# A change to a kernel

A Trainium2 kernel in raw Bass. Each change is traced through the code before it is run; then its result is given, and at the end why.

## The inputs

The reference program's inputs, by name, type and shape:

~~~text
x: float32 [8, 1024, 128]
adj: float32 [1024, 1024]
L0_gnn_W1: float32 [256, 128]
L0_gnn_b1: float32 [256]
L0_gnn_g1: float32 [256]
L0_gnn_be1: float32 [256]
L0_gnn_W2: float32 [128, 256]
L0_gnn_b2: float32 [128]
L0_gnn_g2: float32 [128]
L0_gnn_be2: float32 [128]
L1_gnn_W: float32 [128, 128]
L1_gnn_b_lin: float32 [128]
L1_gnn_b: float32 [128]
L2_gnn_W1: float32 [128, 128]
L2_gnn_b1: float32 [128]
L2_gnn_W2: float32 [128, 128]
L2_gnn_b2: float32 [128]
L3_gnn_W: float32 [128, 128]
L3_gnn_a: float32 [256, 1]
~~~

## The kernel

This version passes the check below. Parts that the changes do not touch are left out, as marked.

~~~python
from contextlib import ExitStack, contextmanager
import concourse.bass as bass
from concourse import mybir
ALU = mybir.AluOpType
ACT = mybir.ActivationFunctionType
F32 = mybir.dt.float32
BF16 = mybir.dt.bfloat16
AX_X = mybir.AxisListType.X
P = 128
N = 1024
NT = N // P
RETIRED = []
# ... lines 13 to 21 left out
def load_adjacency(nc, S, adj, tag="0"):
    with semaphore(nc, "adj_loaded" + tag) as adj_loaded, nc.Block() as block:
# ... lines 24 to 29 left out
def build_constants(nc, S):
    with semaphore(nc, "filled") as filled, semaphore(nc, "selected") as selected, nc.Block() as block:
        @block.gpsimd
        def _(pool):
# ... lines 34 to 36 left out
            nc.gpsimd.affine_select(out=S["ident"][:, :], in_=S["ident"][:, :], compare_op=ALU.not_equal, fill=1.0,
                                    base=0, pattern=[[-1, P]], channel_multiplier=1).then_inc(selected, 1)
# ... lines 39 to 41 left out
def clear_reflectors(nc, S):
    with semaphore(nc, "v_cleared") as v_cleared, nc.Block() as block:
# ... lines 44 to 47 left out
def build_laplacian(nc, S, gcn=False):
    A, L, ident = S["adj"], S["L"], S["ident"]
    with ExitStack() as ctx:
        tag = "g" if gcn else "l"
        sem = lambda n: ctx.enter_context(semaphore(nc, tag + n))
        turned = [ctx.enter_context(nc.psum_tensor(f"{tag}lap_turned{k}", [P, 2, 512], F32)) for k in range(2)]
# ... lines 54 to 60 left out
        chain = sem("lap_chain")
# ... lines 62 to 73 left out
                last = nc.tensor.matmul(drow[:, t // 4, (t % 4) * P:(t % 4) * P + P], S["ones"][:, :], dg[:, t, :],
                                        start=True, stop=True)
# ... lines 76 to 86 left out
            def link(ins):
                n[0] += 1
                ins.then_inc(chain, 1)
                dve.wait_ge(chain, n[0])
# ... lines 91 to 128 left out
NB_P = 16
PADC = 3 * NB_P + 16
XC = N + 3 * NB_P + 1
def tridiagonalise(nc, S):
    A, V, ident, ones = S["L"], S["V"], S["ident"], S["ones"]
    dB, eB, hinv = S["dB"], S["eB"], S["hinv"]
    with ExitStack() as ctx:
        sem = lambda n: ctx.enter_context(semaphore(nc, "tri_" + n))
        sb = lambda n, s, d=F32: ctx.enter_context(nc.sbuf_tensor("tri_" + n, s, d))
# ... lines 138 to 143 left out
        pair = sb("pair", [P, NB_P, 2]); inv = sb("inv", [P, 2])
# ... lines 145 to 161 left out
        step_ranges = [range(numbers[i], numbers[j - 1] + 1) for i, j in zip(starts, starts[1:] + [len(numbers)])]
        panel_done, saved, window_ready, turned, turned_copied, prod_ready, updated, start_ready, low_ready, last_ready = map(
# ... lines 164 to 169 left out
        def chunks(b):
            T = NT - b
            return [(m, c0, min(512, T * P - c0)) for m in range(T) for c0 in range(0, T * P, 512)]
        per_chunks = [len(chunks(bd[0])) if k != last_body else 0 for k, bd in enumerate(bodies)]
        count = [bd[2] for bd in bodies]
# ... lines 175 to 181 left out
        def _(pool):
# ... lines 183 to 189 left out
            nc.gpsimd.affine_select(out=low[:, :], in_=low[:, :], compare_op=ALU.is_gt, fill=0.0, base=0,
                                    pattern=[[-1, P]], channel_multiplier=1).then_inc(low_ready, 1)
            for k, (b, it0, cnt, s0, s1) in enumerate(bodies):
                T = NT - b
# ... lines 194 to 211 left out
        def _(pe):
# ... lines 213 to 217 left out
            for k, (b, it0, cnt, s0, s1) in enumerate(bodies):
                T = NT - b
# ... lines 220 to 279 left out
        def _(act):
            act.wait_ge(low_ready, 7)
            for k, (b, it0, cnt, s0, s1) in enumerate(bodies):
                T = NT - b
                with act.Fori(0, cnt) as it:
# ... lines 285 to 294 left out
                    for s in range(s0, s1):
                        r = s - s0
                        act.wait_ge(norm_ready, r + 1)
                        nc.scalar.activation(mu[:, :], sigma, ACT.Sqrt, bias=tiny[:, :]).then_inc(root_ready, 1)
                        act.wait_ge(s4_ready, r + 1)
                        nc.scalar.activation(sM[:, b:NT], half_M[:, s, 0:T], ACT.Copy, scale=s4[:, s:s + 1]).then_inc(sM_ready, 1)
                        act.wait_ge(xm_ready, r + 1)
                        act.wait_ge(inv_ready, r + 1)
                        nc.scalar.activation(vm[:, b:NT], xm[:, b:NT], ACT.Copy, scale=inv[:, 1:2]).then_inc(vm_ready, 1)
                    act.wait_ge(panel_done, pn + 1)
                    W = s1 - s0
                    j0 = i0 + (s0 - 1)
                    nc.scalar.activation(V[:, b:NT, bass.ds(j0, W)], A[:, b:NT, N + s0:N + s1], ACT.Copy).then_inc(saved, 1)
                    nc.scalar.activation(eB[:, bass.ds(j0, W)], eS[:, s0:s1], ACT.Copy, scale=2.0).then_inc(saved, 1)
                    nc.scalar.activation(hinv[:, bass.ds(j0, W)], tauS[:, s0:s1], ACT.Copy).then_inc(saved, 1)
                    nc.scalar.activation(DS[:, bass.ds(i0 + s0, W)], dS[:, s0:s1], ACT.Copy).then_inc(saved, 1)
                    if k != last_body:
                        act.wait_ge(turned, pn * 2 + 1)
# ... lines 313 to 317 left out
        def _(dve):
            V_ = nc.vector
# ... lines 320 to 330 left out
            for k, (b, it0, cnt, s0, s1) in enumerate(bodies):
                T = NT - b
                act_t = slice(b, NT)
                with dve.Fori(0, cnt) as it:
                    pn = it + panels_before[k]
                    links = 0
                    def mark(ins):
                        nonlocal links
                        links += 1
                        ins.then_inc(chain, 1)
                        return links
                    def after(m):
                        dve.wait_ge(chain, m)
                    dve.wait_ge(window_ready, pn + 1)
                    for s in range(s0, s1):
                        r = s - s0
                        X = xcol(b); H_ = Hw[:, s, 0:T]; z = zS[:, s, 0:T]
                        c3 = lambda a: a[:, b * 2 * NB_P:b * 2 * NB_P + T * 2 * s].rearrange("p (t f s) -> p t f s", f=2, s=s)
                        spread = lambda a: a.rearrange("p (f s) -> p f s", f=2)[:, :, 0:s].unsqueeze(1).broadcast_to([P, T, 2, s])
# ... lines 350 to 354 left out
                        V_.tensor_tensor_reduce(out=x2[:, act_t], in0=X, in1=X, scale=1.0, scalar=0.0, op0=ALU.mult, op1=ALU.add,
                                                accum_out=part[:, 0:1]).then_inc(norm_part, 1)
# ... lines 357 to 362 left out
                        kk = mark(V_.reciprocal(rt[:, :], mu[:, :]))
                        ins = V_.tensor_scalar(f1, pivot(s)[:, 1:2], pivot(s)[:, 1:2], sigma, ALU.mult, ALU.is_lt)
# ... lines 365 to 368 left out
                        else:
                            ins.then_inc(Bn_ready, 1)
                        after(kk)
                        kk = mark(V_.scalar_tensor_tensor(out=S2[:, :], in0=rt[:, :], scalar=sigma, in1=mu[:, :], op0=ALU.mult, op1=ALU.add))
# ... lines 373 to 376 left out
                        kk = mark(V_.scalar_tensor_tensor(out=pair[:, s, :], in0=S2[:, :].broadcast_to([P, 2]), scalar=sg[:, :], in1=pivot(s), op0=ALU.mult, op1=ALU.add))
                        if s:
                            dve.wait_ge(coefs_ready, r + 1 if s0 else r)
                            k_c = mark(V_.tensor_tensor(c3(prodc), v_w(b)[:, :, :, 0:s], spread(coefs), ALU.mult))
                        after(kk)
                        V_.reciprocal(inv[:, :], pair[:, s, :]).then_inc(inv_ready, 1)
                        if s:
                            after(k_b)
                            V_.tensor_tensor(BnS[:, s, 0:T], Cw[:, act_t, s], rowsum[:, act_t], ALU.add).then_inc(Bn_ready, 1)
                            after(k_c)
                            k_c = mark(V_.tensor_reduce(corr[:, act_t], c3(prodc), mybir.AxisListType.XY, ALU.add))
# ... lines 388 to 391 left out
                        k_t = mark(V_.scalar_tensor_tensor(out=gx[:, act_t], in0=X, scalar=inv[:, 0:1], in1=H_, op0=ALU.mult, op1=ALU.add))
                        k_t = turn()
                        after(k_t)
                        if s:
                            k_t = mark(V_.tensor_tensor(tm, trc, corr[:, act_t], ALU.add))
                            after(k_t)
                        dve.wait_ge(s4_ready, r + 1)
                        V_.scalar_tensor_tensor(out=x3[:, act_t], in0=tm, scalar=c4, in1=gx[:, act_t], op0=ALU.mult, op1=ALU.mult,
                                                accum_out=kp[:, 0:1]).then_inc(kappa_part, 1)
                        dve.wait_ge(sM_ready, r + 1)
                        kk = mark(V_.tensor_tensor(qa[:, act_t], tm, sM[:, act_t], ALU.mult))
                        dve.wait_ge(pool_step, 3 * r + 3)
                        V_.scalar_tensor_tensor(out=z, in0=tm, scalar=c4, in1=fB[:, act_t], op0=ALU.mult, op1=ALU.add).then_inc(z_ready, 1)
                        after(kk)
                        kk = mark(V_.tensor_tensor(q[:, act_t], qa[:, act_t], Bc[:, act_t], ALU.add))
                        dve.wait_ge(vm_ready, r + 1)
                        dve.wait_ge(kappa_ready, r + 1)
                        after(kk)
                        V_.scalar_tensor_tensor(out=X, in0=vm[:, act_t], scalar=kappa(s), in1=q[:, act_t], op0=ALU.mult, op1=ALU.subtract).then_inc(x_ready, 1)
                        dve.wait_ge(v_ready, r + 1)
                        dve.wait_ge(c_ready, r + 1)
                        V_.scalar_tensor_tensor(out=wcol(b, s), in0=vcol(b, s), scalar=c_sum, in1=z, op0=ALU.mult, op1=ALU.subtract).then_inc(w_ready, 1)
# ... lines 414 to 416 left out
                    kk = mark(V_.tensor_tensor(eS[:, s0:s1], pair[:, s0:s1, 1], fl[:, s0:s1], ALU.mult))
                    mark(V_.tensor_tensor(dq[:, f0:s1], zS[:, f0:s1, 0], BnS[:, f0:s1, 0], ALU.subtract))
                    if s0 == 0:
                        mark(V_.tensor_tensor(dq[:, 0:1], zS[:, 0, 0:1], Cw[:, b, 0:1], ALU.subtract))
                    kd = mark(V_.tensor_tensor(tauS[:, s0:s1], pair[:, s0:s1, 1], s4[:, s0:s1], ALU.mult))
                    after(kk)
                    kk = mark(V_.tensor_tensor(eS[:, s0:s1], pivots, eS[:, s0:s1], ALU.subtract))
                    after(kd)
                    V_.scalar_tensor_tensor(out=dS[:, s0:s1], in0=kappas, scalar=2.0, in1=dq[:, s0:s1], op0=ALU.mult, op1=ALU.subtract).then_inc(panel_done, 1)
                    if k == last_body:
                        continue
# ... lines 428 to 439 stand in the diff
                        V_.tensor_tensor(a, a, ring[i % 4][:, 0:w], ALU.add).then_inc(updated, 1)
                    dve.wait_ge(saved, pn * 4 + 5)
            b = NT - 1
            L_ = NB_P - 1
            c3 = prodb[:, 0:2 * L_].rearrange("p (f s) -> p f s", f=2)
            dve.wait_ge(rows_ready, L_)
            dve.wait_ge(x_ready, L_)
            dve.wait_ge(w_ready, L_)
            dve.wait_ge(saved, 4 * sum(count) + 1)
            V_.tensor_tensor(c3, v_w(b)[:, 0, :, 0:L_], rows.rearrange("p (f s) -> p f s", f=2)[:, :, 0:L_], ALU.mult).then_inc(last_ready, 1)
# ... lines 450 to 453 left out
            V_.scalar_tensor_tensor(out=part[:, 0:1], in0=A[:, b, XC:XC + 1], scalar=2.0, in1=ident[:, P - 1:P], op0=ALU.mult, op1=ALU.mult)
            dve.wait_ge(last_ready, 3)
            V_.tensor_tensor(DS[:, :].rearrange("p (t m) -> p t m", m=P), DS[:, :].rearrange("p (t m) -> p t m", m=P), ident[:, :].unsqueeze(1).broadcast_to([P, NT, P]),
# ... lines 457 to 468 left out
def norm_relu(nc, S, tag):
    x, h = S["x"], S["h"]
    with ExitStack() as ctx:
        sem = lambda n: ctx.enter_context(semaphore(nc, f"ln{tag}_" + n))
        sb = lambda n, s: ctx.enter_context(nc.sbuf_tensor(f"ln{tag}_" + n, s, F32))
        tot = sb("tot", [P, GR]); mean = sb("mean", [P, GR]); ss = sb("ss", [P, GR]); var = sb("var", [P, GR])
        root = sb("root", [P, GR]); inv = sb("inv", [P, GR]); sq = sb("sq", [P, 2, NT, D])
        chain, centred, squared, summed, var_ready, root_ready = map(
            sem, ("chain", "centred", "squared", "summed", "var_ready", "root_ready"))
        block = ctx.enter_context(nc.Block())
        bc = lambda a, k=D: a.unsqueeze(2).broadcast_to([P, a.shape[1], k])
# ... lines 480 to 489 left out
        def _(dve):
            V = nc.vector
            n = [0]
            def link(ins):
                n[0] += 1
                ins.then_inc(chain, 1)
                dve.wait_ge(chain, n[0])
            link(V.reduce_sum(tot[:, :], x[:, :, :], axis=AX_X))
            link(V.tensor_scalar(mean[:, :], tot[:, :], 1.0 / D, None, ALU.mult))
            def square_sum(b):
                dve.wait_ge(squared, b + 1)
                V.reduce_sum(ss[:, b * NT:(b + 1) * NT], sq[:, b % 2, :, :], axis=AX_X).then_inc(summed, 1)
            for b in range(NB):
                g = slice(b * NT, (b + 1) * NT)
                V.tensor_tensor(h[:, g, :], x[:, g, :], bc(mean[:, g]), ALU.subtract).then_inc(centred, 1)
# ... lines 505 to 519 left out
def load_rows(nc, S, x):
    with semaphore(nc, "x_loaded") as x_loaded, nc.Block() as block:
# ... lines 522 to 526 left out
def store_rows(nc, S, out):
    with semaphore(nc, "out_stored") as out_stored, nc.Block() as block:
# ... lines 529 to 533 left out
def gcn_layer(nc, S, prm):
    x, h, aT = S["x"], S["h"], S["aT"]
    F2, CH, NC = 2, 512, 2 * NB
    with ExitStack() as ctx:
        sem = lambda n: ctx.enter_context(semaphore(nc, "gcn_" + n))
        sb = lambda n, s: ctx.enter_context(nc.sbuf_tensor("gcn_" + n, s, F32))
# ... lines 540 to 547 left out
        (loaded, w_turned, w_ready, hb_ready, agg_done, agg_copied, z_done, z_copied, z_stat, chain, var_ready, root_ready,
         aff_ready, relu_done, o_done, o_copied, y_done, t_done, t_added) = map(sem, (
# ... lines 550 to 562 left out
        def _(pool):
            pool.sem_inc(agg_done, 2)
            with pool.Fori(0, NB) as b:
                pool.wait_ge(agg_done, 2 * b + 2)
                nc.gpsimd.tensor_copy(hb[:, :, :], h[:, bass.ds(b * NT, NT), :]).then_inc(hb_ready, 1)
# ... lines 568 to 571 left out
                nc.tensor.transpose(psT[0][:, f, :], w1[:, f, :], S["ident"][:, :]).then_inc(w_turned, 1)
                nc.tensor.transpose(psT[0][:, 2 + f, :], w2[:, f * P:(f + 1) * P], S["ident"][:, :]).then_inc(w_turned, 1)
# ... lines 574 to 598 left out
                    last = nc.tensor.transpose(psT[i % 2][:, s, :], z[:, 0, i * CH + s * P:i * CH + (s + 1) * P], S["ident"][:, :])
# ... lines 600 to 604 left out
        def _(act):
# ... lines 606 to 608 left out
            with act.Fori(0, NB) as b:
# ... lines 610 to 613 left out
                for c in range(2):
                    for f in range(F2):
                        act.wait_ge(z_done, 4 * b + (2 * c + f + 5))
                        nc.scalar.activation(z[:, f, bass.ds(b * N + c * CH, CH)], psZ[2 * c + f][:, :], ACT.Identity,
                                             bias=vec[:, 0, f:f + 1]).then_inc(z_copied, 1)
# ... lines 619 to 638 left out
            def link(ins):
                n[0] += 1
                ins.then_inc(chain, 1)
                dve.wait_ge(chain, n[0])
# ... lines 643 to 678 left out
def attention_layer(nc, S, prm, dot):
    x, h, adj, ident = S["x"], S["h"], S["adj"], S["ident"]
    tag = "dot_" if dot else "gat_"
    T = NT
    with ExitStack() as ctx:
        sem = lambda n: ctx.enter_context(semaphore(nc, tag + n))
        sb = lambda n, s: ctx.enter_context(nc.sbuf_tensor(tag + n, s, F32))
# ... lines 686 to 807 left out
        def _(dve):
# ... lines 809 to 813 left out
                V.tensor_scalar(rep[:, :], S["ones"][:, :], cols[:, 1:2], None, ALU.mult).then_inc(rep_ready, 1)
                V.tensor_scalar(adj[:, :, :], adj[:, :, :], 0.0, -1e30, ALU.is_equal, ALU.mult).then_inc(chain, 1)
            dve.wait_ge(chain, 1)
            LINKS = 4 * T if dot else 4 * T
            with dve.Fori(0, NB) as b:
                k = [1]
                def link(ins):
                    k[0] += 1
                    ins.then_inc(chain, 1)
                    dve.wait_ge(chain, b * LINKS + k[0])
# ... lines 824 to 831 left out
                def process(t):
# ... lines 833 to 842 left out
                    else:
# ... lines 844 to 848 left out
                        V.tensor_tensor_reduce(out=st, in0=m[:, :], in1=adj[:, t, :], scale=1.0, scalar=-3e38, op0=ALU.add, op1=ALU.max,
                                               accum_out=mx[:, t:t + 1]).then_inc(z_read, 1)
# ... lines 851 to 867 left out
def spectral_layer(nc, S, prm):
    x, h, U, UT = S["x"], S["h"], S["U"], S["UT"]
    with ExitStack() as ctx:
        sem = lambda n: ctx.enter_context(semaphore(nc, "spec_" + n))
        sb = lambda n, s: ctx.enter_context(nc.sbuf_tensor("spec_" + n, s, F32))
# ... lines 873 to 947 left out
def turn_matrix(nc, S, src, dst, tag):
    with ExitStack() as ctx:
# ... lines 950 to 959 left out
                    last = nc.tensor.transpose(pst[t % 4][:, s // 4, (s % 4) * P:(s % 4 + 1) * P], src[:, s, t * P:(t + 1) * P], S["ident"][:, :])
                last.then_inc(done, 1)
        @block.scalar
        def _(act):
            for t in range(0, NT, 2):
                act.wait_ge(done, t + 1)
                nc.scalar.activation(dst[:, t, :], flat(pst[t % 4][:, :, :]), ACT.Copy).then_inc(copied[0], 1)
# ... lines 967 to 971 left out
def back_transform(nc, S):
    V_, U = S["V"], S["U"]
    with ExitStack() as ctx:
        sem = lambda n: ctx.enter_context(semaphore(nc, "bt_" + n))
        sb = lambda n, s: ctx.enter_context(nc.sbuf_tensor("bt_" + n, s, F32))
# ... lines 977 to 981 left out
        rooted, scaled, gram_done, tri_ready, chain, mm, cp, vt_done, vt_copied, c_done, c_copied, u_done, u_sub, sel = (sem(k) for k in names)
        ident = S["ident"]
# ... lines 984 to 1032 left out
        def _(pool):
            for b in range(NT):
                nc.gpsimd.tensor_copy(one[:, b, :], ident[:, :]).then_inc(sel, 1)
            pool.wait_ge(chain, 1)
            nc.gpsimd.affine_select(out=lowP[:, 0, :, :], in_=inv[:, 1, :, :], compare_op=ALU.is_gt, fill=0.0, base=0,
                                    pattern=[[0, NT], [-1, P]], channel_multiplier=1).then_inc(tri_ready, 1)
            nc.gpsimd.affine_select(out=upN[:, 0, :, :], in_=inv[:, 1, :, :], compare_op=ALU.is_gt, fill=0.0, base=0,
                                    pattern=[[0, NT], [1, P]], channel_multiplier=-1).then_inc(tri_ready, 1)
        @block.scalar
        def _(act):
            nc.scalar.activation(root[:, :], S["hinv"][:, :], ACT.Sqrt).then_inc(rooted, 1)
            for i, b in enumerate(reversed(range(NT))):
                act.wait_ge(vt_done, i + 1)
                nc.scalar.activation(vT[:, i % 2, b * P:N], flat(psG[0][:, :, :])[:, b * P:N], ACT.Copy).then_inc(vt_copied, 1)
        @block.vector
        def _(dve):
# ... lines 1049 to 1052 left out
            V.reciprocal(c1[:, :], c1[:, :]).then_inc(rooted, 1)
# ... lines 1054 to 1060 left out
            V.tensor_tensor(V_[:, :, :], V_[:, :, :], root[:, :].unsqueeze(1).broadcast_to([P, NT, N]), ALU.mult).then_inc(scaled, 1)
# ... lines 1062 to 1065 left out
            V.tensor_tensor(inv[:, 0, :, :], one[:, :, :], lowP[:, 0, :, :], ALU.subtract).then_inc(tri_ready, 1)
# ... lines 1067 to 1071 left out
                V.tensor_copy(upN[:, 1 - a, :, :], v3(psG[1])).then_inc(cp, 1)
                dve.wait_ge(mm, 2 * r + 2)
                V.tensor_copy(inv[:, 1 - a, :, :], v3(psG[2])).then_inc(cp, 1)
            n = 0
            for i, b in enumerate(reversed(range(NT))):
                dve.wait_ge(c_done, 2 * i + 1)
                V.tensor_copy(c1[:, :], flat(psG[1][:, :, :])).then_inc(c_copied, 1)
                dve.wait_ge(c_done, 2 * i + 2)
                V.tensor_copy(c2[:, :], flat(psG[1][:, :, :])).then_inc(c_copied, 1)
                for k, t in enumerate(range(b, NT)):
                    n += 1
# ... lines 1083 to 1169 stand in the diff
            link(V.memset(ne2p[:, :], 0.0))
            link(V.scalar_tensor_tensor(out=ne2p[:, 1:N], in0=nep[:, 1:N], scalar=-1.0, in1=nep[:, 1:N], op0=ALU.mult, op1=ALU.mult))
            link(V.tensor_copy(dH[0:HP, :], dB[0:HP, 0:M]))
            link(V.tensor_copy(dH[HP:P, ::-1], dB[HP:P, M:N]))
            link(V.tensor_copy(ne2H[0:HP, :], ne2p[0:HP, 0:M]))
# ... lines 1175 to 1181 stand in the diff
            link(V.tensor_tensor(a2[:, :], a1[:, 0:N], a1[:, 1:N + 1], ALU.add))
            link(V.tensor_tensor(a1[:, 0:N], dB[:, :], a2[:, :], ALU.add))
            link(V.tensor_reduce(bd[:, 0:1], a1[:, 0:N], AX_X, ALU.max))
            link(V.tensor_tensor(a1[:, 0:N], dB[:, :], a2[:, :], ALU.subtract))
# ... lines 1186 to 1233 stand in the diff
                link(V.scalar_tensor_tensor(out=u[:, :], in0=mid[:, 0, :], scalar=ne2p[:, M:M + 1], in1=seq[:, 0, 0, :], op0=ALU.mult, op1=ALU.mult))
                link(V.tensor_tensor(mid[:, 3, :], mid[:, 1, :], mid[:, 2, :], ALU.mult))
                V.tensor_tensor(mid[:, 3, :], mid[:, 3, :], u[:, :], ALU.add).then_inc(middle_ready, 1)
                dve.wait_ge(signs_ready, q + 1)
# ... lines 1238 to 1252 stand in the diff
    dB, nep, ne2p, lam, Y = S["dB"], S["nep"], S["ne2p"], S["lam"], S["Y"]
    with ExitStack() as ctx:
        sem = lambda n: ctx.enter_context(semaphore(nc, "vec_" + n))
        sb = lambda n, s, d=F32: ctx.enter_context(nc.sbuf_tensor("vec_" + n, s, d))
        rF = S["rF"]; rB = S["rB"]
        q = sb("q", [P, 4, NT]); g1 = sb("g1", [P, N]); g2 = sb("g2", [P, N]); C = sb("C", [P, N + 1]); b = sb("b", [P, N]); f = sb("f", [P, N])
        mn = sb("mn", [P, NT]); nn = sb("nn", [P, NT]); gk = sb("gk", [P, NT]); t8 = sb("t8", [P, NT]); root = sb("root", [P, NT])
        UN = 32
        fixed = lambda i: f[:, i * UN * NT:(i + 1) * UN * NT].rearrange("p (s t) -> p s t", t=NT)
        dF, dT, pF, pT = (fixed(i) for i in range(4)); eF = sb("eF", [P, UN]); eT = sb("eT", [P, UN])
        chain, norm_ready, root_ready = map(sem, ("chain", "norm_ready", "root_ready"))
# ... lines 1264 to 1273 left out
        def _(dve):
            n = [0]
            def link(ins):
                n[0] += 1
                ins.then_inc(chain, 1)
                dve.wait_ge(chain, n[0])
# ... lines 1280 to 1283 left out
            for rnd in range(2):
                link(V.memset(pF[:, UN - 1, :], 0.0)); link(V.memset(pT[:, 0, :], 0.0))
                for t in range(NT):
                    link(V.tensor_scalar(Y[:, t, :], dB[:, :], lam[:, t:t + 1], None, ALU.subtract))
                with dve.Fori(0, N // UN) as it:
                    i0 = it * UN
                    j0 = it * (-UN) + (N - UN)
                    k = 0
                    def step(ins):
                        nonlocal k
                        k += 1
                        ins.then_inc(chain, 1)
                        dve.wait_ge(chain, it * (6 * UN + 6) + (n[0] + k - 1))
                    rows = lambda arr, i: arr[:, :, bass.ds(i, UN)].rearrange("p t s -> p s t")
                    step(V.tensor_copy(dF[:, :, :], rows(Y, i0)))
                    step(V.tensor_copy(eF[:, :], ne2p[:, bass.ds(i0, UN)]))
                    step(V.tensor_copy(dT[:, :, :], rows(Y, j0)))
# ... lines 1301 to 1419 left out
def program(nc, x, adj, prm, out):
    RETIRED.clear()
    with ExitStack() as ctx:
        sb = lambda n, s, d=F32: ctx.enter_context(nc.sbuf_tensor(n, s, d))
        mat = lambda n, k=N: nc.sbuf_tensor(n, [P, NT, k], F32)
        S = {"ident": sb("ident", [P, P]), "ident16": sb("ident16", [P, P], BF16), "ones": sb("ones", [P, P]), "deg": sb("deg", [P, NT]),
             "x": sb("x", [P, GR, D])}
# ... lines 1427 to 1500 left out
~~~

## The check

Each version is built for the chip and then run in the instruction-level simulator with its race detector on. The run must end, and the outputs must be finite and agree with the reference within bounds. A version can fail by a data race, a semaphore race, a deadlock, NaN or inf, wrong values, a read of memory that it has not written, or a refusal by the build. The simulator fills memory that was never written with NaN and refuses most reads of bytes that still belong to an earlier tile.

## Change 1, to the kernel above

~~~diff
--- before.py
+++ after.py
@@ -428,12 +428,12 @@
                     after(kk)
                     dve.wait_ge(x_ready, s1 - s0)
                     dve.wait_ge(turned, pn * 2 + 2)
-                    for numbers_ in step_ranges:
-                        dve.sem_clear(numbers_)
                     for h in range((T + 3) // 4):
                         w = min(4, T - 4 * h) * P
                         last = V_.tensor_copy(PTb[:, (b + 4 * h) * P:(b + 4 * h) * P + w], ring[2 + h][0:2 * NB_P, 0:w])
                     last.then_inc(turned_copied, 1)
+                    for numbers_ in step_ranges:
+                        dve.sem_clear(numbers_)
                     for i, (m, c0, w) in enumerate(chunks(b)):
                         dve.wait_ge(prod_ready, it * per_chunks[k] + (chunks_before[k] + i + 1))
                         a = A[:, b + m, b * P + c0:b * P + c0 + w]
@@ -1083,87 +1083,120 @@
                     dve.wait_ge(u_done, n)
                     V.tensor_tensor(U[:, t, :], U[:, t, :], flat(psG[2 + k % 2][:, :, :]), ALU.subtract).then_inc(u_sub, 1)
             dve.wait_ge(u_sub, n)
-PASSES = 7
+REFINE = 3
 PTS = 7
 GRP = 8
+PACK = 8
 KEEP = 1e-20
+I32 = mybir.dt.int32
 def eigenvalues(nc, S):
     dB, eB, nep, ne2p, lam, ident = S["dB"], S["eB"], S["nep"], S["ne2p"], S["lam"], S["ident"]
     HP = P // 2
     M = N // 2
     B = 2 * NT
     W = B * PTS
+    HW = W // 2
     NG = M // GRP
+    GRID = HP * W
+    ROWS = 4
+    FILLS = HP // ROWS
+    NPASS = REFINE + 1
     with ExitStack() as ctx:
         sem = lambda n: ctx.enter_context(semaphore(nc, "ev_" + n))
         sb = lambda n, s, d=F32: ctx.enter_context(nc.sbuf_tensor("ev_" + n, s, d))
-        a1 = sb("a1", [P, N + 1]); a2 = sb("a2", [P, N]); bd = sb("bound", [P, 4]); width = sb("width", [P, PASSES + 1])
-        frac = sb("frac", [P, B, PTS]); kth = sb("kth", [P, B]); x = sb("x", [P, B, PTS]); lo = sb("lo", [P, B])
+        a1 = sb("a1", [P, N + 1]); a2 = sb("a2", [P, N]); bd = sb("bound", [P, 4]); width = sb("width", [P, NPASS + 1])
+        frac = sb("frac", [P, B, PTS]); grid = sb("grid", [P, W]); kth = sb("kth", [P, B]); kth8 = sb("kth8", [P, NT]); kbias = sb("kbias", [P, NT])
+        x = sb("x", [P, B, PTS]); lo = sb("lo", [P, B]); base = sb("base", [P, 1])
         dH = sb("dH", [P, M]); ne2H = sb("ne2H", [P, M])
-        dG = sb("dG", [P, 8 * GRP]); ne2G = sb("ne2G", [P, 8 * GRP])
-        seq = sb("seq", [P, 2, GRP + 2, W]); sgn = sb("sgn", [P, 2, GRP + 1, W]); prod = sb("prod", [P, GRP, W]); acc = sb("acc", [P, GRP, W])
-        u = sb("u", [P, W]); mx = sb("mx", [P, W]); same = sb("same", [P, W]); ge = sb("ge", [P, B, PTS]); nb = sb("nb", [P, B])
-        swap = sb("swap", [P, P]); fold = sb("fold", [P, P]); top = sb("top", [P, 1]); bottom = sb("bottom", [P, 1])
+        dG = sb("dG", [P, PACK * GRP]); ne2G = sb("ne2G", [P, PACK * GRP])
+        seq = sb("seq", [P, 2, GRP + 2, W]); sgn = sb("sgn", [P, 2, GRP + 1, W], BF16); prod = sb("prod", [P, 2, GRP, W], BF16)
+        u = sb("u", [P, W]); mx = sb("mx", [P, W]); um = sb("um", [P, W], BF16); none = sb("none", [P, GRP // 2 * W], BF16)
+        Sg = sb("Sg", [P, W]); ge = sb("ge", [P, B, PTS]); nb = sb("nb", [P, B])
+        swap = sb("swap", [P, P]); fold16 = sb("fold16", [P, P], BF16); top = sb("top", [P, 1]); bottom = sb("bottom", [P, 1])
         mid = sb("mid", [P, 4, W]); ms = sb("mid_sign", [P, 4, W])
+        below = sb("below", [P, NT, FILLS]); idx = sb("idx", [P, NT]); idx2 = sb("idx2", [P, NT]); flat1 = sb("flat1", [P, ROWS * W]); junkV = sb("junkV", [P, ROWS * W]); junkA = sb("junkA", [P, ROWS * W])
         other = ctx.enter_context(nc.psum_tensor("ev_other", [P, 512], F32))[:, 0:2 * W].rearrange("p (s w) -> p s w", s=2)
-        total = ctx.enter_context(nc.psum_tensor("ev_total", [P, 512], F32))[:, 0:W]
+        agree = ctx.enter_context(nc.psum_tensor("ev_agree", [P, 512], F32))[:, 0:GRP // 2 * W]
+        turned = ctx.enter_context(nc.psum_tensor("ev_turned", [P, 512], F32))[:, 0:NT]
+        spread = [ctx.enter_context(nc.psum_tensor(f"ev_spread{k}", [P, 512], F32))[:, 0:ROWS * W] for k in range(4)]
         dummy = sb("dummy", [P, 2])
-        chain, tables, sgn_done, sgn_free, counted, cleared, swapped, middle_ready, signs_ready, folded, halves_counted = map(
-            sem, ("chain", "tables", "sgn_done", "sgn_free", "counted", "cleared", "swapped", "middle_ready", "signs_ready",
-                  "folded", "halves_counted"))
+        setup, chain, tables, seq_ready, sgn_done, prod_ready, counted, ends_ready, swapped, middle_ready, signs_ready, halves_ready, folded, grid_ready, \
+            spread_ready, compared, idx_ready, idx_swapped, row_done = map(
+                sem, ("setup", "chain", "tables", "seq_ready", "sgn_done", "prod_ready", "counted", "ends_ready", "swapped", "middle_ready", "signs_ready",
+                      "halves_ready", "folded", "grid_ready", "spread_ready", "compared", "idx_ready", "idx_swapped", "row_done"))
         block = ctx.enter_context(nc.Block())
-        LINKS = 2 * GRP + 4
-        HEAD, TAIL = 31, 15
-        PACK = 8
-        first = [HEAD + q * (NG // PACK * (PACK * LINKS + 2) + TAIL) for q in range(PASSES)]
+        halves = (slice(0, HW), slice(HW, W))
         @block.gpsimd
         def _(pool):
-            nc.gpsimd.memset(dummy[:, 0:1], 0.0).then_inc(sgn_free, 2)
             nc.gpsimd.iota(frac[:, :, :], pattern=[[0, B], [1, PTS]], base=1, channel_multiplier=0,
                            allow_small_or_imprecise_dtypes=True).then_inc(tables, 1)
             nc.gpsimd.iota(kth[:, :], pattern=[[P, B]], base=-N, channel_multiplier=2,
                            allow_small_or_imprecise_dtypes=True).then_inc(tables, 1)
-            for q in range(PASSES):
-                if q:
-                    pool.wait_ge(cleared, q)
-                base = q * (1 + 2 * NG)
-                nc.gpsimd.memset(acc[:, :, :], 0.0).then_inc(counted, 1)
-                with pool.Fori(0, NG // 2) as pair:
-                    g = pair * 2
-                    for z in range(2):
-                        pool.wait_ge(sgn_done, g + (q * NG + z + 2))
-                        pool.wait_ge(counted, 2 * g + (base + 2 * z + 1))
-                        nc.gpsimd.tensor_tensor(prod[:, :, :], sgn[:, z, 0:GRP, :], sgn[:, z, 1:GRP + 1, :], ALU.mult).then_inc(counted, 1)
-                        pool.wait_ge(counted, 2 * g + (base + 2 * z + 2))
-                        nc.gpsimd.tensor_tensor(acc[:, :, :], acc[:, :, :], prod[:, :, :], ALU.add).then_inc(counted, 1)
-                        nc.gpsimd.memset(dummy[:, 0:1], 0.0).then_inc(sgn_free, 1)
+            nc.gpsimd.iota(kth8[:, :], pattern=[[2 * P, NT]], base=-N, channel_multiplier=2,
+                           allow_small_or_imprecise_dtypes=True).then_inc(tables, 1)
+            nc.gpsimd.iota(grid[:, :], pattern=[[1, W]], base=1, channel_multiplier=W,
+                           allow_small_or_imprecise_dtypes=True).then_inc(tables, 1)
+            nc.gpsimd.memset(none[:, :], 0.0).then_inc(tables, 1)
+            nc.gpsimd.memset(flat1[:, :], 1.0).then_inc(tables, 1)
         @block.scalar
         def _(act):
-            nc.scalar.activation(dummy[:, 1:2], S["ones"][:, 0:1], ACT.Copy).then_inc(sgn_done, 1)
-            for q in range(PASSES):
+            nc.scalar.activation(dummy[:, 1:2], S["ones"][:, 0:1], ACT.Sign).then_inc(sgn_done, 1)
+            for q in range(NPASS):
                 with act.Fori(0, NG // PACK) as it:
-                    g = it * PACK
                     for y in range(PACK):
-                        z = y % 2
-                        act.wait_ge(chain, it * (PACK * LINKS + 2) + (first[q] + 2 + y * LINKS + 2 * GRP))
-                        act.wait_ge(sgn_free, g + (q * NG + y + 1))
-                        nc.scalar.activation(sgn[:, z, :, :], seq[:, z, 1:GRP + 2, :], ACT.Sign).then_inc(sgn_done, 1)
+                        g = it * PACK + (q * NG + y)
+                        act.wait_ge(seq_ready, g + 1)
+                        act.wait_ge(prod_ready, it * PACK + (q * (NG + 1) + y + 1))
+                        nc.scalar.activation(sgn[:, y % 2, :, :], seq[:, y % 2, 1:GRP + 2, :], ACT.Sign).then_inc(sgn_done, 1)
                 act.wait_ge(middle_ready, q + 1)
                 nc.scalar.activation(ms[:, :, :], mid[:, :, :], ACT.Sign).then_inc(signs_ready, 1)
+                if q == 0:
+                    act.wait_ge(grid_ready, 1)
+                    for c in range(1, FILLS, 2):
+                        act.wait_ge(spread_ready, c + 1)
+                        for t in range(NT):
+                            nc.scalar.activation(junkA[:, :], spread[c % 4], ACT.Sign, bias=kbias[:, t:t + 1], scale=-1.0, accum_out=below[:, t, c:c + 1]).then_inc(row_done, 1)
+                            act.wait_ge(row_done, c // 2 * NT + t + 1)
+                        nc.scalar.copy(dummy[:, 1:2], kbias[:, 0:1]).then_inc(compared, 1)
         @block.tensor
         def _(pe):
-            for q in range(PASSES):
-                pe.wait_ge(chain, first[q] + (NG // PACK) * (PACK * LINKS + 2))
+            pe.wait_ge(tables, 6)
+            for q in range(NPASS):
+                def count(z):
+                    for h in range(2):
+                        last = nc.tensor.matmul(agree, fold16[:, :], prod[:, z, h * (GRP // 2):(h + 1) * (GRP // 2), :].rearrange("p s w -> p (s w)"),
+                                                start=False, stop=False, skip_group_check=True)
+                    last.then_inc(counted, 1)
+                pe.wait_ge(prod_ready, q * (NG + 1) + 2)
+                nc.tensor.matmul(agree, fold16[:, :], none[:, :], start=True, stop=False, skip_group_check=True)
+                with pe.Fori(0, NG // PACK) as it:
+                    for y in range(PACK):
+                        pe.wait_ge(prod_ready, it * PACK + (q * (NG + 1) + y + 2))
+                        count(y % 2)
+                pe.wait_ge(prod_ready, (q + 1) * (NG + 1) + 1)
+                count(NG % 2)
+                pe.wait_ge(ends_ready, q + 1)
                 nc.tensor.matmul(other, swap[:, :], seq[:, 0, 0:2, :], start=True, stop=True).then_inc(swapped, 1)
-                pe.wait_ge(halves_counted, q + 1)
-                nc.tensor.matmul(total, fold[:, :], same[:, :], start=True, stop=True).then_inc(folded, 1)
+                pe.wait_ge(halves_ready, q + 1)
+                nc.tensor.matmul(agree[:, 0:W], fold16[:, :], um[:, :], start=False, stop=True, skip_group_check=True).then_inc(folded, 1)
+                if q == 0:
+                    pe.wait_ge(grid_ready, 1)
+                    for c in range(FILLS):
+                        if c >= 4:
+                            pe.wait_ge(compared, c - 3 + (c - 3) % 2)
+                        for r in range(ROWS):
+                            i = c * ROWS + r
+                            last = nc.tensor.matmul(spread[c % 4][:, r * W:(r + 1) * W], ident[:, i:i + 1].broadcast_to([P, P]), Sg[:, :], start=True, stop=True)
+                        last.then_inc(spread_ready, 1)
+                    pe.wait_ge(idx_ready, 1)
+                    nc.tensor.matmul(turned, swap[:, :], idx[:, :], start=True, stop=True).then_inc(idx_swapped, 1)
         @block.vector
         def _(dve):
             n = [0]
             def link(ins):
                 n[0] += 1
-                ins.then_inc(chain, 1)
-                dve.wait_ge(chain, n[0])
+                ins.then_inc(setup, 1)
+                dve.wait_ge(setup, n[0])
             V = nc.vector
             link(V.memset(nep[:, :], 0.0))
             link(V.tensor_scalar(nep[:, 1:N], eB[:, 0:N - 1], -1.0, None, ALU.mult))
@@ -1175,7 +1208,7 @@
             link(V.tensor_copy(ne2H[HP:P, ::-1], ne2p[HP:P, M + 1:N + 1]))
             link(V.tensor_copy(swap[:, 0:HP], ident[:, HP:P]))
             link(V.tensor_copy(swap[:, HP:P], ident[:, 0:HP]))
-            link(V.tensor_tensor(fold[:, :], ident[:, :], swap[:, :], ALU.add))
+            link(V.tensor_tensor(fold16[:, :], ident[:, :], swap[:, :], ALU.add))
             link(V.reduce_sum(top[:, :], ident[:, 0:HP], axis=AX_X))
             link(V.tensor_scalar(bottom[:, :], top[:, :], -1.0, None, ALU.add))
             link(V.scalar_tensor_tensor(out=a1[:, :], in0=nep[:, :], scalar=-1.0, in1=nep[:, :], op0=ALU.mult, op1=ALU.max))
@@ -1186,48 +1219,76 @@
             link(V.tensor_reduce(bd[:, 1:2], a1[:, 0:N], AX_X, ALU.min))
             link(V.tensor_tensor(bd[:, 2:3], bd[:, 0:1], bd[:, 1:2], ALU.subtract))
             link(V.tensor_scalar(bd[:, 3:4], bd[:, 2:3], 1e-3, 1e-6, ALU.mult, ALU.add))
-            link(V.tensor_tensor(bd[:, 1:2], bd[:, 1:2], bd[:, 3:4], ALU.subtract))
+            link(V.tensor_tensor(base[:, :], bd[:, 1:2], bd[:, 3:4], ALU.subtract))
             link(V.scalar_tensor_tensor(out=width[:, 0:1], in0=bd[:, 3:4], scalar=2.0, in1=bd[:, 2:3], op0=ALU.mult, op1=ALU.add))
-            dve.wait_ge(tables, 2)
+            dve.wait_ge(tables, 6)
             link(V.scalar_tensor_tensor(out=kth[:, :], in0=bottom[:, :].broadcast_to([P, B]), scalar=float(P), in1=kth[:, :],
                                         op0=ALU.mult, op1=ALU.add))
-            link(V.memset(lo[:, :], 0.0))
-            link(V.tensor_scalar(lo[:, :], lo[:, :], bd[:, 1:2], None, ALU.add))
-            assert n[0] == HEAD - 5, n
-            for q in range(PASSES):
-                link(V.tensor_scalar(width[:, q + 1:q + 2], width[:, q:q + 1], 1.0 / (PTS + 1), None, ALU.mult))
-                link(V.tensor_scalar(x[:, :, :], frac[:, :, :], width[:, q + 1:q + 2], None, ALU.mult))
-                link(V.tensor_tensor(x[:, :, :], x[:, :, :], lo[:, :].unsqueeze(2).broadcast_to([P, B, PTS]), ALU.add))
-                xw = x[:, :, :].rearrange("p t m -> p (t m)")
+            link(V.scalar_tensor_tensor(out=grid[:, :], in0=bottom[:, :].broadcast_to([P, W]), scalar=float(GRID), in1=grid[:, :],
+                                        op0=ALU.mult, op1=ALU.add))
+            link(V.tensor_scalar(kbias[:, :], kth8[:, :], 0.5, None, ALU.add))
+            V.memset(prod[:, :, :, :], 0.0).then_inc(prod_ready, 1)
+            V.memset(um[:, :], 0.0).then_inc(counted, 2)
+            xw = x[:, :, :].rearrange("p t m -> p (t m)")
+            for q in range(NPASS):
+                if q == 0:
+                    link(V.tensor_scalar(width[:, 1:2], width[:, 0:1], 1.0 / (GRID + 1), None, ALU.mult))
+                    link(V.tensor_scalar(xw, grid[:, :], width[:, 1:2], base[:, :], ALU.mult, ALU.add))
+                else:
+                    link(V.tensor_scalar(width[:, q + 1:q + 2], width[:, q:q + 1], 1.0 / (PTS + 1), None, ALU.mult))
+                    link(V.tensor_scalar(x[:, :, :], frac[:, :, :], width[:, q + 1:q + 2], None, ALU.mult))
+                    link(V.tensor_tensor(x[:, :, :], x[:, :, :], lo[:, :].unsqueeze(2).broadcast_to([P, B, PTS]), ALU.add))
                 link(V.memset(seq[:, 0, 0, :], 0.0))
                 link(V.memset(seq[:, 0, 1, :], 1.0))
-                assert n[0] == first[q], (n, first)
+                link(V.memset(sgn[:, 1, :, :], 0.0))
                 with dve.Fori(0, NG // PACK) as it:
-                    g = it * PACK
                     k = 0
-                    def step(ins):
+                    def mark(ins):
                         nonlocal k
                         k += 1
                         ins.then_inc(chain, 1)
-                        dve.wait_ge(chain, it * (PACK * LINKS + 2) + (n[0] + k))
-                    step(V.tensor_copy(dG[:, :], dH[:, bass.ds(it * (PACK * GRP), PACK * GRP)]))
-                    step(V.tensor_copy(ne2G[:, :], ne2H[:, bass.ds(it * (PACK * GRP), PACK * GRP)]))
+                        return k
+                    def after(m):
+                        dve.wait_ge(chain, m)
+                    mark(V.tensor_copy(dG[:, :], dH[:, bass.ds(it * (PACK * GRP), PACK * GRP)]))
+                    kk = mark(V.tensor_copy(ne2G[:, :], ne2H[:, bass.ds(it * (PACK * GRP), PACK * GRP)]))
+                    ready = [kk, kk]
                     for y in range(PACK):
                         z = y % 2
                         for s in range(GRP):
                             i = y * GRP + s
-                            step(V.scalar_tensor_tensor(out=u[:, :], in0=xw, scalar=dG[:, i:i + 1], in1=seq[:, z, s + 1, :],
-                                                        op0=ALU.subtract, op1=ALU.mult))
-                            step(V.scalar_tensor_tensor(out=seq[:, z, s + 2, :], in0=seq[:, z, s, :], scalar=ne2G[:, i:i + 1], in1=u[:, :],
-                                                        op0=ALU.mult, op1=ALU.add))
-                        step(V.tensor_reduce(mx[:, :], seq[:, z, GRP:GRP + 2, :].rearrange("p s w -> p w s"), AX_X, ALU.max,
-                                             apply_absolute_value=True))
-                        step(V.tensor_scalar(mx[:, :], mx[:, :], 1e-36, None, ALU.max))
-                        step(V.reciprocal(mx[:, :], mx[:, :]))
-                        dve.wait_ge(sgn_done, g + (q * NG + y + 1))
-                        step(V.tensor_tensor(seq[:, 1 - z, 0:2, :], seq[:, z, GRP:GRP + 2, :],
-                                             mx[:, :].unsqueeze(1).broadcast_to([P, 2, W]), ALU.mult))
-                n[0] += (NG // PACK) * (PACK * LINKS + 2)
+                            ku = [0, 0]
+                            for c, h in enumerate(halves):
+                                after(ready[c])
+                                ku[c] = mark(V.scalar_tensor_tensor(out=u[:, h], in0=xw[:, h], scalar=dG[:, i:i + 1], in1=seq[:, z, s + 1, h],
+                                                                    op0=ALU.subtract, op1=ALU.mult))
+                            for c, h in enumerate(halves):
+                                after(ku[c])
+                                ins = V.scalar_tensor_tensor(out=seq[:, z, s + 2, h], in0=seq[:, z, s, h], scalar=ne2G[:, i:i + 1], in1=u[:, h],
+                                                             op0=ALU.mult, op1=ALU.add)
+                                ready[c] = mark(ins)
+                            if s == 3:
+                                dve.wait_ge(sgn_done, it * PACK + (q * NG + y + 1))
+                                dve.wait_ge(counted, it * PACK + (q * (NG + 1) + y + 1))
+                                V.tensor_tensor(prod[:, z, :, :], sgn[:, 1 - z, 0:GRP, :], sgn[:, 1 - z, 1:GRP + 1, :], ALU.mult).then_inc(prod_ready, 1)
+                        kr = [0, 0]
+                        for c, h in enumerate(halves):
+                            after(ready[c])
+                            ins = V.tensor_reduce(mx[:, h], seq[:, z, GRP:GRP + 2, h].rearrange("p s w -> p w s"), AX_X, ALU.max, apply_absolute_value=True)
+                            kr[c] = mark(ins)
+                        V.memset(dummy[:, 0:1], 0.0).then_inc(seq_ready, 1)
+                        for c, h in enumerate(halves):
+                            after(kr[c])
+                            kr[c] = mark(V.tensor_scalar(mx[:, h].bitcast(I32), mx[:, h].bitcast(I32), 0x7F800000, 0x7F000000, ALU.bitwise_and, ALU.bitwise_xor))
+                        for c, h in enumerate(halves):
+                            after(kr[c])
+                            ready[c] = mark(V.tensor_tensor(seq[:, 1 - z, 0:2, h], seq[:, z, GRP:GRP + 2, h], mx[:, h].unsqueeze(1).broadcast_to([P, 2, HW]), ALU.mult))
+                    after(max(ready))
+                    dve.sem_clear(range(chain.num, chain.num + 1))
+                dve.wait_ge(sgn_done, (q + 1) * NG + 1)
+                V.memset(dummy[:, 0:1], 0.0).then_inc(ends_ready, 1)
+                dve.wait_ge(counted, (q + 1) * (NG + 1))
+                V.tensor_tensor(prod[:, NG % 2, :, :], sgn[:, 1, 0:GRP, :], sgn[:, 1, 1:GRP + 1, :], ALU.mult).then_inc(prod_ready, 1)
                 dve.wait_ge(swapped, q + 1)
                 link(V.tensor_copy(mid[:, 0:2, :], other))
                 link(V.tensor_copy(mid[:, 2, :], seq[:, 0, 1, :]))
@@ -1238,15 +1299,34 @@
                 link(V.tensor_tensor(u[:, :], ms[:, 3, :], ms[:, 2, :], ALU.mult))
                 link(V.tensor_tensor(u[:, :], u[:, :], ms[:, 1, :], ALU.subtract))
                 link(V.tensor_tensor(u[:, :], u[:, :], ms[:, 0, :], ALU.mult))
-                dve.wait_ge(counted, (q + 1) * (1 + 2 * NG))
-                V.tensor_reduce(same[:, :], acc[:, :, :].rearrange("p s w -> p w s"), AX_X, ALU.add).then_inc(cleared, 1)
-                dve.wait_ge(cleared, q + 1)
-                V.scalar_tensor_tensor(out=same[:, :], in0=u[:, :], scalar=top[:, :], in1=same[:, :], op0=ALU.mult, op1=ALU.add).then_inc(halves_counted, 1)
+                V.tensor_scalar(um[:, :], u[:, :], top[:, :], None, ALU.mult).then_inc(halves_ready, 1)
                 dve.wait_ge(folded, q + 1)
-                link(V.tensor_tensor(ge[:, :, :], total.rearrange("p (b m) -> p b m", b=B), kth[:, :].unsqueeze(2).broadcast_to([P, B, PTS]), ALU.is_le))
-                link(V.reduce_sum(nb[:, :], ge[:, :, :], axis=AX_X))
-                link(V.scalar_tensor_tensor(out=lo[:, :], in0=nb[:, :], scalar=width[:, q + 1:q + 2], in1=lo[:, :], op0=ALU.mult, op1=ALU.add))
-            link(V.tensor_scalar(width[:, 0:1], width[:, PASSES:PASSES + 1], 0.5, None, ALU.mult))
+                total = V.tensor_reduce(Sg[:, :], agree.rearrange("p (s w) -> p w s", w=W), AX_X, ALU.add)
+                if q:
+                    link(total)
+                    link(V.tensor_tensor(ge[:, :, :], Sg[:, :].rearrange("p (b m) -> p b m", b=B), kth[:, :].unsqueeze(2).broadcast_to([P, B, PTS]), ALU.is_le))
+                    link(V.reduce_sum(nb[:, :], ge[:, :, :], axis=AX_X))
+                    link(V.scalar_tensor_tensor(out=lo[:, :], in0=nb[:, :], scalar=width[:, q + 1:q + 2], in1=lo[:, :], op0=ALU.mult, op1=ALU.add))
+                    continue
+                total.then_inc(grid_ready, 1)
+                for c in range(0, FILLS, 2):
+                    dve.wait_ge(spread_ready, c + 1)
+                    for t in range(NT):
+                        link(V.scalar_tensor_tensor(out=junkV[:, :], in0=spread[c % 4], scalar=kth8[:, t:t + 1], in1=flat1[:, :], op0=ALU.is_le, op1=ALU.mult,
+                                                    accum_out=below[:, t, c:c + 1]))
+                    V.memset(dummy[:, 0:1], 0.0).then_inc(compared, 1)
+                dve.wait_ge(compared, FILLS)
+                link(V.reduce_sum(idx[:, :], below[:, :, 0:FILLS:2], axis=AX_X))
+                link(V.reduce_sum(idx2[:, :], below[:, :, 1:FILLS:2], axis=AX_X))
+                link(V.tensor_scalar(idx2[:, :], idx2[:, :], float(ROWS * W * FILLS // 2), 0.5, ALU.add, ALU.mult))
+                V.tensor_tensor(idx[:, :], idx[:, :], idx2[:, :], ALU.add).then_inc(idx_ready, 1)
+                dve.wait_ge(idx_swapped, 1)
+                dve.wait_ge(idx_ready, 1)
+                for rows_, even, odd in ((slice(0, HP), idx, turned), (slice(HP, P), turned, idx)):
+                    V.tensor_copy(lo[rows_, 0:B:2], even[rows_, :])
+                    link(V.tensor_copy(lo[rows_, 1:B:2], odd[rows_, :]))
+                link(V.tensor_scalar(lo[:, :], lo[:, :], width[:, 1:2], base[:, :], ALU.mult, ALU.add))
+            link(V.tensor_scalar(width[:, 0:1], width[:, NPASS:NPASS + 1], 0.5, None, ALU.mult))
             link(V.tensor_scalar(lam[0:HP, :], lo[0:HP, 0:B:2], width[0:HP, 0:1], None, ALU.add))
             link(V.tensor_scalar(lam[HP:P, :], lo[HP:P, 1:B:2], width[HP:P, 0:1], None, ALU.add))
 def eigenvectors(nc, S):
~~~

### Trace

1. The hunks, in order.
- `tridiagonalise`: the `sem_clear` of `step_ranges` moves behind the `PTb` copies and `turned_copied`.
- `eigenvalues` head: new tiles, bf16 `sgn`/`prod`/`um`/`none`/`fold16`, PSUM `agree`, `turned`, four `spread`, 19 semaphores. GpSimd only fills tables. ScalarE waits on `seq_ready` and `prod_ready`. PE counts into `agree` and fills `spread`. `link` moves to `setup`.
- `fold` becomes `fold16`.
- VectorE loop: two column halves, `prod` on VectorE, bitwise rescale, `chain` cleared per trip.
- Tail: `um`, `Sg`, grid comparison, `compared`, `idx`, `lo`.

2. Sizes. B=16, W=112, HW=56, NG=64, GRID=7168, FILLS=16, NPASS=4. `agree` and each `spread` use 448 fp32 columns, inside 512. PSUM takes 1+1+1+4 = 7 banks of 8. SBUF loses `acc` (3584 B) and half of `sgn` (4032 B) and gains about 7.5 KiB, so the net change is small.

3. Moved clear. Can a step semaphore be waited on or raised across it? The waits `x_ready` and `turned >= pn*2+2` still precede the clear, and the `updated` increments still follow it. `turned_copied` can now fire before the clear. What PE and GpSimd do after that increment is left out, so this place stays open.

4. `chain` per trip. The marks number 2 + 8·(32+6) = 306. The last mark is `ready[1]`, and `after(max(ready))` waits for 306 before `dve.sem_clear`, so no increment is outstanding. ScalarE and PE no longer wait on `chain`. `u[:, h]` is rewritten only after `after(ready[c])`, which covers its reader. `dG` is rewritten after the wait for 306.

5. `seq` to ScalarE. The `seq_ready` memset issues after `after(ready[0])` and `after(ready[1])`, so row GRP+1 is written. `sgn_done` starts at 1 and group g raises it to q·64+g+2. At s==3 of group g VectorE waits for q·64+g+1, which is group g−1. That wait precedes the write of `seq[:, 1-z, 0:2]`. The writes of group g+1 into slot 1−z lie behind it as well.

6. `sgn`. `prod_ready` starts at 1 and group j raises it to q·65+j+2. ScalarE group g waits for q·65+g+1, the product of group g−1, which is the last reader of `sgn[:, z]`. Group 0 reads `sgn[:, 1]`, zeroed by a linked memset. That memset follows `sgn_done >= (q+1)*NG+1` of the pass before.

7. `prod`. `counted` starts at 2 and count j raises it to q·65+j+3. Group g waits for q·65+g+1, which is count g−2, the same slot. The closing product waits for q·65+65, count 62, slot 0. For g=0 and q=1 the wait is 66, count 63, yet slot 0 was last read by count 64. Is that a gap? VectorE waited `folded >= 1` earlier, and the Trainium skill, "TensorE: Matmul & The Clock Gate", states that matmuls start and end in program order, so count 64 has ended. `counted` has two sources, but the first wait (≥1) precedes any PE count, so only the `um` memset meets it.

8. `agree`. The `start=True` matmul writes zeros over all 448 columns, using `none`, which `tables >= 6` covers. The later matmuls add. It waits `prod_ready >= q*65+2`, raised after the previous `Sg` reduce has been waited on. The reduce waits `folded`. All counts are integers, exact in fp32, and the bf16 operands are small integers, exact too.

9. Rescale. The exponent e becomes e xor 254: 127→129, 128→126, 0→254. The scale is a power of two, and an all-zero pair stays 0. Only e=1 gives inf, which needs a maximum near 1e-38. Whether the builder accepts these integer immediates or the stride-0 `ident` operand, the Trainium skill does not say.

10. `compared`. Two engines raise it.
- VectorE, even c: `V.memset(dummy[:, 0:1], 0.0).then_inc(compared, 1)`.
- ScalarE, odd c: `nc.scalar.copy(...).then_inc(compared, 1)`.
- PE: `pe.wait_ge(compared, c - 3 + (c - 3) % 2)` gives 2 for c=4 and 5, 4 for c=6 and 7, up to 12 for c=14 and 15.

Fills 0 to 3 are issued without any wait. VectorE needs only `spread_ready` 1 and 3 for fills 0 and 2, and ScalarE only 2 and 4 for fills 1 and 3. Is either engine's increment ordered with the other's? VectorE links through `setup` and ScalarE through `row_done`, and neither waits on the other inside these loops. The value 2 can therefore come from {V0, A1}, {V0, V2} or {A1, A3}. The code intends only the first.

11. Consequence. With {V0, V2}, PE passes the wait for c=5 and writes `spread[1]` while ScalarE still reads fill 1. With {A1, A3}, c=4 overwrites `spread[0]` under VectorE. At the value 4, {V0, V2, V4, A1} lets c=7 overwrite `spread[3]` before A3. The Trainium skill, "PSUM — Partial Sum Buffer", states that a PE write and another engine's read in one bank and quadrant collide and give wrong data. The ambiguity of the wait exists on every schedule. The collision needs one engine to run a whole fill ahead.

12. Remaining places. `dve.wait_ge(compared, FILLS)` needs all 16 increments, so every column of `below` is written before the sums. `kbias` is linked before `grid_ready`. `junkA` is ordered by `row_done` values 1 to 64. `idx2` = (Σsign + 3584)/2 counts the odd fills, with `kth8` even and the bias at +0.5. `turned` waits `idx_ready`, and its readers wait `idx_swapped`. The unlinked `lo` copy touches columns disjoint from the linked one behind it, and all 16 columns are written. `ends_ready` follows the wait for 306, so PE reads a finished `seq[:, 0, 0:2]`.

13. Weighing. The recurrence, sign and count pipelines close at every wait, and no cycle appears. The first fault on the printed lines is PE's wait `compared >= 2` at c=4 of pass 0, which unordered increments from two engines can meet. It is certain on every schedule and ranks above the PSUM data race, which comes after that wait. The moved clear, if faulty, would also be a semaphore race. A build refusal over the new operands remains possible but rests on nothing printed. The forecast is a semaphore race.

Verdict before the run: it fails with a semaphore race (chance of passing: 14 in 100).

### Result

The version failed with a semaphore race.

~~~text
SemaphoreRace: DVE (I-25411) increments semaphore 151:ev_compared from 2 to 3 and is not ordered after PE (I-24373)'s wait for it >= 2, which can be met by Activation (I-24002) (incremented it to 2) and also by this update: on hardware the wait may pass after either.
~~~

## Trying a fix

Step 10 found this fault: DVE (I-25411) and Activation (I-24002) are the two unordered raisers of `ev_compared`, and PE (I-24373) is the wait for 2. One semaphore per raising engine, each PE wait on its bank's reader, ties every count to one engine's order.

~~~diff
--- before.py
+++ after.py
@@ -1122,7 +1122,7 @@
         dummy = sb("dummy", [P, 2])
         setup, chain, tables, seq_ready, sgn_done, prod_ready, counted, ends_ready, swapped, middle_ready, signs_ready, halves_ready, folded, grid_ready, \
-            spread_ready, compared, idx_ready, idx_swapped, row_done = map(
+            spread_ready, compared, compared_odd, idx_ready, idx_swapped, row_done = map(
                 sem, ("setup", "chain", "tables", "seq_ready", "sgn_done", "prod_ready", "counted", "ends_ready", "swapped", "middle_ready", "signs_ready",
-                      "halves_ready", "folded", "grid_ready", "spread_ready", "compared", "idx_ready", "idx_swapped", "row_done"))
+                      "halves_ready", "folded", "grid_ready", "spread_ready", "compared", "compared_odd", "idx_ready", "idx_swapped", "row_done"))
         block = ctx.enter_context(nc.Block())
         halves = (slice(0, HW), slice(HW, W))
@@ -1158,5 +1158,5 @@
                             nc.scalar.activation(junkA[:, :], spread[c % 4], ACT.Sign, bias=kbias[:, t:t + 1], scale=-1.0, accum_out=below[:, t, c:c + 1]).then_inc(row_done, 1)
                             act.wait_ge(row_done, c // 2 * NT + t + 1)
-                        nc.scalar.copy(dummy[:, 1:2], kbias[:, 0:1]).then_inc(compared, 1)
+                        nc.scalar.copy(dummy[:, 1:2], kbias[:, 0:1]).then_inc(compared_odd, 1)
         @block.tensor
         def _(pe):
@@ -1184,5 +1184,5 @@
                     for c in range(FILLS):
                         if c >= 4:
-                            pe.wait_ge(compared, c - 3 + (c - 3) % 2)
+                            pe.wait_ge(compared_odd if c % 2 else compared, c // 2 - 1)
                         for r in range(ROWS):
                             i = c * ROWS + r
@@ -1316,5 +1316,5 @@
                                                     accum_out=below[:, t, c:c + 1]))
                     V.memset(dummy[:, 0:1], 0.0).then_inc(compared, 1)
-                dve.wait_ge(compared, FILLS)
+                dve.wait_ge(compared_odd, FILLS // 2)
                 link(V.reduce_sum(idx[:, :], below[:, :, 0:FILLS:2], axis=AX_X))
                 link(V.reduce_sum(idx2[:, :], below[:, :, 1:FILLS:2], axis=AX_X))
~~~

Fill c waits for c // 2 - 1, from 1 at c = 4 and 5 to 6 at c = 14 and 15, so exactly the reader of fill c - 4 has finished. VectorE waits for all 8 ScalarE increments; its own columns are linked through `setup`. No cycle appears. One more semaphore is taken, and a fault in `idx`, the refinement passes or the values may have been hidden. Passing is the likelier outcome. Chance of passing: 85 in 100.

The patched version passed the check.

The run confirms the split of `compared` and nothing past the simulator; the patched version was not run on a chip. The patch cures the fault: each wait names the reader of fill c−4, with no more order than the bank's reuse needs. It takes one more semaphore and gives up no part of the change. The moved `sem_clear` passed only together with the rest, so no run tested it alone. No other printed place had to be mended to pass the check.

## Why change 1 failed

The deciding rule comes from the wait for at least a count. An increment that it did not count is safe when it is ordered after the wait, or after the increments that were counted; an increment ordered after neither races when the wait can also be met by it in place of a counted one. Before the change there was no `spread` ring, and GpSimd alone raised `sgn_free`, which released the `sgn` slots.

A chip could be harmed (not run): if fills 0 and 2 finish first, PE overwrites `spread[1]` under ScalarE. Such an overlap in one bank and quadrant raises a collision error and mostly corrupts the read.

The trace in hindsight. Step 10 decided it, and it holds. The second fault, the PSUM overwrite of step 11, follows from the same wait and is absent from the patched version. Step 3 rested on left-out lines; the patched version keeps the moved `sem_clear`, so the simulator accepts it, which settles nothing about the chip. The doubt of step 9 is settled for the build: the integer immediates and the broadcast `ident` operand were accepted. One sentence of step 9 is too wide: at e = 254 the xor gives exponent 0 and a scale of 0, which is no power of two.

To carry over. When a change splits the readers of a buffer ring between two engines, list every set of increments that can reach each partial wait value on the release semaphore. If the engines do not wait on each other, a partial value of a shared count names no particular buffer when an increment ordered after neither the wait nor the counted increments can also meet it in place of a counted one. Give each engine its own semaphore, or order the increments so that only the intended ones can meet the wait.
